# A change to a kernel

A Trainium2 kernel in raw Bass. Each change is traced through the code before it is run; then its result is given, and at the end why.

## The inputs

From the reference program:

~~~python
kernel_name = 'mk_vit_tower_cls_d1_tok_img512_r4_8c1fb7'
~~~

The reference program's inputs, by name, type and shape:

~~~text
x: float32 [32, 1, 128, 128]
cls_tok: float32 [1, 1, 128]
L0_tok_W1_w: float32 [128, 256]
L0_tok_W1_b: float32 [128]
L0_tok_W1_sw: float32 [128, 256]
L0_tok_W1_sb: float32 [128]
L0_tok_W2_w: float32 [128, 256]
L0_tok_W2_b: float32 [128]
L0_tok_W2_sw: float32 [128, 256]
L0_tok_W2_sb: float32 [128]
L0_tok_W3_w: float32 [128, 128]
L0_tok_W3_b: float32 [128]
L0_tok_eps_in1: float32 [256]
L0_tok_eps_out1: float32 [128]
L0_tok_eps_in2: float32 [256]
L0_tok_eps_out2: float32 [128]
L0_attn_Wq: float32 [128, 128]
L0_attn_bq: float32 [128]
L0_attn_Wk: float32 [128, 128]
L0_attn_bk: float32 [128]
L0_attn_Wv: float32 [128, 128]
L0_attn_bv: float32 [128]
L0_attn_Wo: float32 [128, 128]
L0_attn_bo: float32 [128]
L0_attn_rel_k: float32 [137, 16]
L0_attn_rel_v: float32 [137, 16]
L0_ffn_Wr: float32 [8, 128]
L0_ffn_br: float32 [8]
L0_ffn_W1: float32 [8, 128, 256]
L0_ffn_b1: float32 [8, 256]
L0_ffn_W2: float32 [8, 256, 128]
L0_ffn_b2: float32 [8, 128]
~~~

## The kernel

This version passes the check below. Parts that the changes do not touch are left out, as marked.

~~~python
from contextlib import ExitStack
import numpy as np
import concourse.bass as bass
from concourse import mybir
ALU = mybir.AluOpType
ACT = mybir.ActivationFunctionType
AX_X = mybir.AxisListType.X
F32 = mybir.dt.float32
F32R = mybir.dt.float32r
P = 128
IMG = 32
NPATCH = 64
PAIRS = IMG // 2
TOK = IMG * NPATCH
C = 128
PIX = 256
H, HD = 8, 16
PJ = H // 2
HALF = P // 2
QC = NPATCH + 1
# ... lines 21 to 24 left out
TPB = BLK // P
MAX_REL = 68
SCALE = 1.0 / float(np.sqrt(C))
EPS = 1e-5
ALL = TOK + IMG
# ... lines 30 to 33 left out
AHEAD = 4
K_ID, K_PE, K_E8, K_VM, K_E8T = 0, 128, 256, 384, 512
K_PM, K_HP, K_KP, K_PR, K_PRIO = 640, 644, 646, 648, 664
K_ALL = 672
V_B1, V_SB1, V_EO1, V_B2, V_SB2, V_EO2, V_BQ, V_BK, V_BV, V_FB1 = 0, 1, 2, 3, 4, 5, 6, 7, 8, 9
NVEC = V_FB1 + E * FH // P
M_W3, M_WR, M_RK, M_RV, M_XC = 0, 128, 136, 265, 330
M_ALL = 331
IN_BANKS = (6, 7, 0, 1)
Y_BANKS = (3, 5, 4, 5)
OP_BANKS = (1, 2, 3, 5)
REL_BANKS = (4, 5, 6, 0)
CLS = 128 + M_ALL
def constants():
    p = np.arange(P)[:, None]
    c = np.arange(P)[None, :]
    k = np.zeros((P, K_ALL), np.float32)
    k[:, K_ID:K_ID + P] = p == c
    pos = np.arange(NPATCH, dtype=np.float32)[:, None]
    div = np.exp(np.arange(0, C, 2, dtype=np.float32) * np.float32(-np.log(10000.0) / C))
    ang = pos * div
    pe = np.stack([np.sin(ang), np.cos(ang)], axis=-1).reshape(NPATCH, C)
    k[:, K_PE:K_PE + C] = np.concatenate([pe, pe], axis=0)
    k[:, K_E8:K_E8 + P] = p // HD == c % H
# ... lines 58 to 61 left out
    k[:, K_KP:K_KP + 2] = p // NPATCH == np.arange(2)
# ... lines 63 to 65 left out
def vit_kernel(nc, consts, x, cls_tok, W1_w, W1_b, W1_sw, W1_sb, W2_w, W2_b, W2_sw, W2_sb, W3_w, W3_b,
               eps_in1, eps_out1, eps_in2, eps_out2, Wq, bq, Wk, bk, Wv, bv, Wo, bo, rel_k, rel_v,
               Wr, br, fW1, fb1, fW2, fb2, out):
    with ExitStack() as ctx:
        def sb(name, cols, parts=P):
            return ctx.enter_context(nc.sbuf_tensor(name, [parts, cols], F32))
        def sem(name):
            return ctx.enter_context(nc.semaphore(name))
        banks = ctx.enter_context(nc.psum_tensor("banks", [P, 8 * 512], F32))
        bank = [banks[:, 512 * i:512 * (i + 1)] for i in range(8)]
        kc = sb("kc", K_ALL)
        ident = kc[:, K_ID:K_ID + P]
        region_c = sb("region_c", PJ * IMG * QC)
        PT = region_c[:, :].rearrange("p (j b q) -> p j b q", j=PJ, b=IMG)
        gate = region_c[:, 2 * TOK:3 * TOK]
        region_d = sb("region_d", 2 * 2 * ALL)
        QP = region_d[:, 0:2 * TOK].rearrange("p (j b q) -> p j b q", j=2, b=IMG)
# ... lines 83 to 91 left out
        QT = sb("QT", ALL)
        xn2T = QT
# ... lines 94 to 97 left out
        region_e = sb("region_e", 4 * 520)
        xi = region_e
        tc_ = region_e
        SP = [region_e[:, 520 * i:520 * i + 520] for i in range(4)]
# ... lines 102 to 110 left out
        ST = [stb[:, 0:512], stb[:, 512:1024]]
# ... lines 112 to 146 left out
        kcq = sb("kcq", NPATCH)
        vcq = sb("vcq", NPATCH)
        Sc = sb("Sc", PAIRS * H)
        cx = sb("cx", 2 * QC)
        p0d = sb("p0d", 4 * NPATCH)
        sml = sb("sml", 16)
        p0x = sb("p0x", IMG)
        ptt = sb("ptt", NPATCH)
        top = sb("top", 2 * H)
# ... lines 156 to 167 left out
        region_a = early.enter_context(nc.sbuf_tensor("region_a", [P, 8192], F32))
        xraw = region_a[:, 0:4096].rearrange("p (s n) -> p s n", s=2)
        xperm = region_a[:, 4096:8192]
        A2 = region_a[:, :].rearrange("p (j b q) -> p j b q", j=PJ, b=IMG)
        region_b = early.enter_context(nc.sbuf_tensor("region_b", [P, 4096], F32))
        xT = region_b[:, :].rearrange("p (r t) -> p r t", r=2)
        KM = region_b[:, :].rearrange("p (t s) -> p t s", s=2)
        early.close()
        w1_sb = sb("w1_sb", E * FH)
        w2_all = sb("w2_all", E * 2 * C)
        w2_sb = w2_all[:, :].rearrange("p (e s d) -> p e s d", e=E, s=2)
        w1_hi, w1_lo, x_hi, x_lo = (ctx.enter_context(nc.sbuf_tensor(n, [P, w], F32R)) for n, w in (
            ("w1_hi", E * FH), ("w1_lo", E * FH), ("x_hi", ALL), ("x_lo", ALL)))
        names = """d_const d_rows d_bias d_w1 d_w2 d_x0 d_x1 d_x2 d_small d_rel d_rvd d_attn d_ffn d_fw1 d_out d_out2 w1hi_ok w1_split
        xlo_ok xloD_ok xhi_ok vec_ps vecs_ok eo_act ei_act wn_ok wnT_ps wnT_okA wnT_ok cls_n misc_ps misc_ok nb_ok d_w0
# ... lines 183 to 189 stand in the diff
        S = {n: sem(n) for n in names}
        def chain(eng, name):
            n = [0]
            def link(ins):
                n[0] += 1
                ins.then_inc(S[name], 1)
                eng.wait_ge(S[name], n[0])
            return link
        UNITS = [(e, blk, s) for blk in range(5) for e in range(2) for s in range(2)]
# ... lines 199 to 203 left out
            return i - 3 if i < 12 else 0 if i < 14 else i - 5 if i < 18 else i - 3
        def out_expert(e, g):
            n = 5 * e + g
            return n if n < AHEAD else n + 7
        def groups(e):
            return LAST if e == E - 1 else GROUPS
        def out_base(c):
            return AHEAD + 2 + c
        def out_done(u):
# ... lines 213 to 218 stand in the diff
        relk8 = rel_k.unsqueeze(1)
        relv8 = rel_v.unsqueeze(1)
        @block.sync
        def _(sp_):
            xv = x.rearrange("(s b) o (i r) w -> s (b o i) (r w)", s=2, i=8)
            for half in range(2):
                sp_.dma_start(xraw[:, 0, half * 1024:(half + 1) * 1024],
                              xv[0, :, half * 1024:(half + 1) * 1024]).then_inc(S[f"d_x{half}"], 16)
            for r, b in ((V_EO1, eps_out1), (V_EO2, eps_out2), (V_B1, W1_b), (V_SB1, W1_sb), (V_B2, W2_b),
                         (V_SB2, W2_sb)):
                sp_.dma_start(rows[r:r + 1, :], b.unsqueeze(0)).then_inc(S["d_rows"], 16)
            for i, w in enumerate((W2_w, W2_sw)):
                sp_.dma_start(wprep[:, 2 + i, :], w).then_inc(S["d_w2"], 16)
            sp_.dma_start(xraw[:, 1, :], xv[1]).then_inc(S["d_x2"], 16)
            for i, w in enumerate((Wq, Wk, Wv, Wo)):
                sp_.dma_start(wqkvo[:, i * C:(i + 1) * C], w).then_inc(S["d_attn"], 16)
            for par in range(2):
                src = bass.AP(tensor=rel_v.tensor, offset=rel_v.offset + 5 * HD, ap=[[HD, NPATCH], [1, QC * HD]])
                sp_.dma_start(region_d[NPATCH * par:NPATCH * par + NPATCH, 3072:3072 + QC * HD], src).then_inc(S["d_rvd"], 16)
# ... lines 238 to 251 stand in the diff
            for g, tiles in enumerate(LAST[1:], 1):
                sp_.wait_ge(S["acc_ok"], out_done(out_expert(E - 1, g)))
                tt = slice(tiles[0], tiles[-1] + 1)
                for f in range(2):
                    sp_.dma_start(oq[f][:, tt, :], acc[32 * f:32 * f + 32, tt, :]).then_inc(S["d_out"], 16)
            sp_.wait_ge(S["d_out"], 16 * 2 * (len(LAST) - 1))
        @block.gpsimd
        def _(pool):
# ... lines 260 to 282 left out
            g.tensor_tensor(clsn[0:1, 2:3], clsn[0:1, 1:2], mhalf[0:1, 0:1], ALU.pow).then_inc(S["rstd_c"], 1)
            bb = [P, BLK // NPATCH, NPATCH]
# ... lines 285 to 288 left out
            def class_key(n):
                b = slice(n * BLK, (n + 1) * BLK)
# ... lines 291 to 297 left out
                g.tensor_tensor(tc_[:, b].rearrange("p (b q) -> p b q", q=NPATCH),
                                QT[:, b].rearrange("p (b q) -> p b q", q=NPATCH),
# ... lines 300 to 305 left out
            for n in range(NBLK):
                hv = h0[:, n * BLK:(n + 1) * BLK].rearrange("p (t c) -> p t c", c=C)
                ins = g.tensor_tensor(hv, hv, bob[:, :].unsqueeze(1).to_broadcast([P, TPB, C]), ALU.add)
            ins.then_inc(S["h0o_ok"], 1)
            g.memset(lg[:, PAIRS * E:NT * E], 0.0).then_inc(S["lz_ok"], 1)
            g.tensor_tensor(clsr[0:IMG, :], clsr[0:IMG, :], bob[0:IMG, :], ALU.add).then_inc(S["cb_ok"], 1)
            def difference(p):
                o = slice(8 * (p % 2), 8 * (p % 2) + 8)
                pool.wait_ge(S["top_ok"], p + 1)
                if p >= 4:
                    pool.wait_ge(S["pc_ok"], p - 3)
                g.tensor_tensor(SP[p % 4][:, 512:520], ntop[:, o], nSc[:, p * H:(p + 1) * H], ALU.subtract)\
                    .then_inc(S["dc_ok"], 1)
            def normalised(p):
                pool.wait_ge(S["r_ok"], p + 1)
                e_, r_ = SP[p % 4], rsum[:, 8 * (p % 2):8 * (p % 2) + 8]
                js = PJ if p < PAIRS - 1 else PJ // 2
                ev = e_[:, 0:P * js].rearrange("p (j s k) -> p j s k", j=js, s=2)
                rv = r_[:, 0:2 * js].rearrange("p (j s) -> p j s", j=js).unsqueeze(3).to_broadcast([P, js, 2, NPATCH])
                g.tensor_tensor(ev, ev, rv, ALU.mult).then_inc(S["pn_ok"], 1)
                g.tensor_tensor(PcA[:, p * H:(p + 1) * H], e_[:, 512:520], r_, ALU.mult).then_inc(S["pc_ok"], 1)
            def repeat(u):
                pool.wait_ge(S["pc_ok"], 2 * u + 2)
                if u >= 2:
                    pool.wait_ge(S["pcT_ps"], u - 1)
                g.tensor_copy(pc_rep[:, 2 * (u % 2):2 * (u % 2) + 2, :, :].rearrange("p r h d -> p (r h) d"),
                              PcA[:, 16 * u:16 * u + 16].unsqueeze(2).to_broadcast([P, 16, HD]))\
                    .then_inc(S["rep_ok"], 1)
# ... lines 334 to 342 left out
            def deviation2(n):
                m, w = (P, TPB) if n < NBLK else (IMG, 1)
                t = slice(n * TPB, n * TPB + w)
# ... lines 346 to 357 left out
        def _(act):
# ... lines 359 to 364 left out
            def evac_xT(t):
                act.wait_ge(S["xT_ps"], t + 1)
                s, r, jh = t // 4, (t // 2) % 2, t % 2
                dst = xT[:, r, s * 1024:(s + 1) * 1024].rearrange("p (m g j) -> p g m j", g=2, j=4)[:, jh]
                a.activation(dst, bank[t % 2][:, :].rearrange("p (j m) -> p m j", j=4), ACT.Copy)\
                    .then_inc(S["xT_evA"], 1)
            def mish(n):
                b = slice(n * BLK, (n + 1) * BLK)
# ... lines 373 to 376 left out
            def root_sign(i):
                b = slice(i * PIX, (i + 1) * PIX)
# ... lines 379 to 404 left out
            def evac_xn(n):
                b = slice(n * BLK, (n + 1) * BLK)
                act.wait_ge(S["xnT_ps"], n + 1)
                a.activation(xnT[:, b], bank[2 + n % 2][:, :], ACT.Copy).then_inc(S["xnT_ok"], 1)
            def evac_qk(n):
                b = slice(n * BLK, (n + 1) * BLK)
                act.wait_ge(S["q_ps"], n + 1)
                a.activation(QT[:, b], bank[6][:, :], ACT.Identity, bias=vecs[:, V_BQ:V_BQ + 1])\
# ... lines 413 to 416 left out
            def evac_v(n):
# ... lines 418 to 420 left out
                for b2 in range(2):
                    for s in range(2):
                        last = a.activation(
                            VBD[NPATCH * s:NPATCH * (s + 1), 8 * n + b2:8 * n + 8:2, :]
                            .rearrange("p r (j s d) -> p r j s d", s=2, d=HD)[:, :, :, s],
                            bank[n % 2][NPATCH * b2:NPATCH * (b2 + 1), :]
# ... lines 427 to 436 left out
            for i in range(8):
                act.wait_ge(S["a2_ps"], i + 1)
                a.activation(A2[:, 0:2, :, 8 * i:8 * i + 8].rearrange("p j b q -> p (j b) q"),
                             bank[a2_bank(i, 0)].rearrange("p (q m) -> p m q", q=8), ACT.Copy)\
                    .then_inc(S["a2_evA"], 1)
                if i == 1:
                    act.wait_ge(S["q0z_ok"], 1)
                    a.activation(q0w[:, 24:32], kc[:, K_E8:K_E8 + H], ACT.Copy, scale=clsv[:, 0:1])\
                        .then_inc(S["q0_ok"], 1)
                    a.activation(q0r, kc[:, K_E8:K_E8 + 32], ACT.Copy, scale=clsv[:, 0:1]).then_inc(S["q0_ok"], 1)
            for i in range(1, PAIRS + 1):
                if i == 4:
                    act.wait_ge(S["cx_ok"], 1)
                    a.activation(cx[:, :], cx[:, :], ACT.Exp, scale=SCALE).then_inc(S["cexp_ok"], 1)
                p = i - 1
                act.wait_ge(S["top_ok"], p + 1)
                if p >= 4:
                    act.wait_ge(S["pt_ps"], p - 3)
# ... lines 455 to 469 stand in the diff
            def evac_x2(n):
                m = BLK if n < NBLK else IMG
                act.wait_ge(S["x2T_ps"], n + 1)
                a.activation(x_hi[:, n * BLK:n * BLK + m], bank[7][:, 0:m], ACT.Copy).then_inc(S["xhi_ok"], 1)
                a.activation(xn2T[:, n * BLK:n * BLK + m], bank[7][:, 0:m], ACT.Copy).then_inc(S["x2T_ok"], 1)
            def gelu(i):
                e, blk, s = UNITS[i]
                act.wait_ge(S["h_ps"], i + 1)
# ... lines 478 to 482 left out
            def norm2(n):
# ... lines 484 to 487 left out
                for i in range(TPB if n < NBLK else 1):
                    t = n * TPB + i
                    last = a.activation(ST[n % 2][0:m, i * C:(i + 1) * C], KT[0:m, t * C:(t + 1) * C], ACT.Identity,
                                        bias=nmr[0:m, t:t + 1], scale=rstd[0:m, t:t + 1])
# ... lines 492 to 511 left out
            a.activation(lg[:, :], lg[:, :], ACT.Exp).then_inc(S["lexp_ok"], 1)
# ... lines 513 to 523 left out
            for g, tiles in enumerate(LAST[1:], 1):
                act.wait_ge(S["acc_ok"], out_done(out_expert(E - 1, g)))
                tt = slice(tiles[0], tiles[-1] + 1)
# ... lines 527 to 530 left out
        def _(dve):
            v = nc.vector
            link = chain(dve, "dve_c")
            def mark(ins):
                marks[0] += 1
                ins.then_inc(S["dve_m"], 1)
                return marks[0]
# ... lines 538 to 546 left out
            def evac_xT(t):
                dve.wait_ge(S["xT_ps"], t + 1)
                s, r, jh = t // 4, (t // 2) % 2, t % 2
                dst = xT[:, r, s * 1024:(s + 1) * 1024].rearrange("p (m g j) -> p g m j", g=2, j=4)[:, jh]
                v.tensor_copy(dst, bank[t % 2][:, :].rearrange("p (j m) -> p m j", j=4)).then_inc(S["xT_evD"], 1)
# ... lines 552 to 560 left out
            for w in range(2):
# ... lines 562 to 569 left out
                v.tensor_tensor(wn[:, w, :], wn[:, w, :], wprep[:, 2 * w, :], ALU.add).then_inc(S["wn_ok"], 1)
            link(v.tensor_tensor(nb[:, 2:4], vecs[:, V_SB1:V_SB2 + 1:3], eo[:, 6:8], ALU.mult))
            v.tensor_tensor(nb[:, 0:2], nb[:, 2:4], vecs[:, V_B1:V_B2 + 1:3], ALU.add).then_inc(S["nb_ok"], 1)
# ... lines 573 to 577 left out
            v.tensor_scalar(clsn[0:1, 1:2], mv[0:1, 1:2], EPS, None, ALU.add).then_inc(S["ve_c"], 1)
# ... lines 579 to 581 left out
            dve.wait_ge(S["rstd_c"], 1)
# ... lines 583 to 590 left out
            link(v.tensor_tensor(posb[:, :], posb[:, :], kc[:, K_PE:K_PE + C], ALU.add))
            def inner(n):
                b = slice(n * BLK, (n + 1) * BLK)
                dve.wait_ge(S["in_ps"], n + 1)
                dve.wait_ge(S["gate_ok"], n + 1)
                v.scalar_tensor_tensor(xi[:, b], bank[IN_BANKS[n]][:, :], nb[:, 1:2], gate[:, b], op0=ALU.add,
                                       op1=ALU.mult).then_inc(S["xi_ok"], 1)
            def embed(n):
                b = slice(n * BLK, (n + 1) * BLK)
                dve.wait_ge(S["y_ps"], n + 1)
                v.tensor_tensor(h0[:, b].rearrange("p (t c) -> p t c", c=C),
                                bank[Y_BANKS[n]][:, :].rearrange("p (t c) -> p t c", c=C),
                                posb[:, :].unsqueeze(1).to_broadcast([P, TPB, C]), ALU.add)\
# ... lines 604 to 606 left out
            def moments(src, n, w, m, done):
                for t in range(n * TPB, n * TPB + w):
                    last = v.bn_stats(stats[0:m, 6 * t:6 * t + 6], src[0:m, t * C:(t + 1) * C])
# ... lines 610 to 613 left out
                both = mv[0:m, 2 * n * TPB:2 * (n * TPB + w)].rearrange("p (t s) -> p t s", s=2)
                if done == "ve2_ok" and n < 3:
                    v.tensor_scalar(nmr[0:m, n * TPB:n * TPB + w], both[:, :, 0], -1.0, None, ALU.mult)\
                        .then_inc(S["nm_ok"], 1)
                v.tensor_scalar(ve[0:m, n * TPB:n * TPB + w], both[:, :, 1],
                                EPS, None, ALU.add).then_inc(S[done], 1)
            def normalise(src, n, w, m, wait, done, read, count):
# ... lines 621 to 623 left out
                for i in range(w):
                    t = n * TPB + i
                    last = v.tensor_scalar(ST[n % 2][0:m, i * C:(i + 1) * C], src[0:m, t * C:(t + 1) * C],
                                           mv[0:m, 2 * t:2 * t + 1], rstd[0:m, t:t + 1], ALU.subtract, ALU.mult)
                last.then_inc(S[done], 1)
            def masked_queries(n):
                b = slice(n * BLK, (n + 1) * BLK)
                dve.wait_ge(S["QT_ok"], n + 1)
                for j in range(2):
                    last = v.tensor_scalar(QPf[:, j, b], QT[:, b], kc[:, K_PM + j:K_PM + j + 1], None, ALU.mult)
                last.then_inc(S["QP_ok"], 1)
            def masked_keys(n):
                b = slice(n * BLK, (n + 1) * BLK)
                dve.wait_ge(S["KT_ok"], n + 1)
                for s in range(2):
                    last = v.tensor_scalar(KM[:, b, s], KT[:, b], kc[:, K_HP + s:K_HP + s + 1], None, ALU.mult)
# ... lines 640 to 648 left out
            link(v.tensor_tensor(clsv[:, 0:2], bank[2][:, CLS:CLS + 2], vecs[:, V_BQ:V_BK + 1], ALU.add))
            link(v.tensor_copy(clsv[:, 2:3], bank[2][:, CLS + 2:CLS + 3]))
            link(v.tensor_tensor(clsv[:, 3:4], clsv[:, 1:2], relkT[:, 64:65], ALU.add))
            link(v.tensor_tensor(clsv[:, 4:5], clsv[:, 3:4], clsv[:, 0:1], ALU.mult))
            v.tensor_tensor(clsv[:, 5:6], clsv[:, 2:3], relvT[:, 64:65], ALU.add).then_inc(S["clsv_ok"], 1)
            v.tensor_scalar(kcq[:, :], misc[:, M_RK + 63:M_RK - 1:-1], clsv[:, 1:2], None, ALU.add)\
                .then_inc(S["kcq_ok"], 1)
            v.tensor_scalar(vcq[:, :], misc[:, M_RV + 63:M_RV - 1:-1], clsv[:, 2:3], None, ALU.add)
# ... lines 657 to 674 left out
            masked_keys(3)
            def red(g):
                dve.wait_ge(S["tcT_ps"], g + 1)
                v.tensor_reduce(Sc[:, g * 32:g * 32 + 32], bank[4 + g][:, :].rearrange("p (m d) -> p m d", d=HD), axis=AX_X,
                                op=ALU.add).then_inc(S["tc_red"], 1)
            for i in range(8):
                dve.wait_ge(S["a2_ps"], i + 1)
                v.tensor_copy(A2[:, 2:4, :, 8 * i:8 * i + 8].rearrange("p j b q -> p (j b) q"),
                              bank[a2_bank(i, 1)].rearrange("p (q m) -> p m q", q=8))\
# ... lines 684 to 711 stand in the diff
                        dve.wait_ge(S["e_ok"], p - 1)
                        dve.wait_ge(S["dc_ok"], p - 1)
                    v.scalar_tensor_tensor(ntop[:, o], top[:, o], -SCALE, nSc[:, p * H:(p + 1) * H], op0=ALU.mult,
                                           op1=ALU.min).then_inc(S["top_ok"], 1)
                if r is not None:
                    after(total)
                    if r >= 2:
# ... lines 719 to 729 stand in the diff
                              bank[4 + p % 2][:, :].rearrange("p (j b q) -> p j b q", j=PJ, b=2)).then_inc(S["pt_ok"], 1)
            cv = cx[:, :].rearrange("p (b k) -> p b k", b=2)
            m2, c00, r2 = sml[:, 2:4], sml[:, 4:5], sml[:, 6:8]
            def class_scores():
                dve.wait_ge(S["c0_ps"], 1)
                cps = bank[7][:, 0:P].rearrange("p (b k) -> p b k", b=2)
                v.tensor_copy(c00, bank[7][:, P:P + 1])
                link(v.tensor_reduce(m2, cps, axis=AX_X, op=ALU.max))
                link(v.tensor_scalar(m2, m2, c00, None, ALU.max))
                v.tensor_tensor(cv[:, :, 0:NPATCH], cps, m2.unsqueeze(2).to_broadcast([P, 2, NPATCH]), ALU.subtract)
                v.tensor_scalar(cv[:, :, NPATCH], m2, -1.0, c00, ALU.mult, ALU.add).then_inc(S["cx_ok"], 1)
            def class_probs():
                dve.wait_ge(S["cexp_ok"], 1)
                link(v.tensor_reduce(r2, cv, axis=AX_X, op=ALU.add))
                link(v.reciprocal(sml[:, 8:10], r2))
                v.tensor_tensor(p0d[:, :].rearrange("p (b s k) -> p b s k", b=2, s=2),
                                cv[:, :, 0:NPATCH].unsqueeze(2).to_broadcast([P, 2, 2, NPATCH]),
                                sml[:, 8:10].unsqueeze(2).unsqueeze(3).to_broadcast([P, 2, 2, NPATCH]), ALU.mult)
                link(v.tensor_tensor(sml[:, 10:12], cv[:, :, NPATCH], sml[:, 8:10], ALU.mult))
# ... lines 749 to 752 left out
            def class_turned():
                dve.wait_ge(S["p0T_ps"], 1)
                for b2 in range(2):
                    pv = bank[6][:, b2 * P:(b2 + 1) * P].rearrange("p (r j s) -> p r j s", r=PAIRS, j=PJ)
                    tv = ptt[:, :].rearrange("p (r j) -> p r j", j=PJ)
                    link(v.tensor_scalar(tv, pv[:, :, :, 1], kc[:, K_KP + 1:K_KP + 2], None, ALU.mult))
                    last = v.scalar_tensor_tensor(PT[:, :, b2:IMG:2, NPATCH].rearrange("p j r -> p r j"),
                                                  pv[:, :, :, 0], kc[:, K_KP:K_KP + 1], tv, op0=ALU.mult,
                                                  op1=ALU.add)
# ... lines 762 to 768 stand in the diff
            def outputs(u):
                dve.wait_ge(S["w1_ps"], u + 1)
                o = bank[6 + u % 2][:, 0:4 * QC].rearrange("p (b q) -> p b q", b=4)
                dve.wait_ge(S["pcx_ok"], u + 1)
                v.scalar_tensor_tensor(OTq[:, :, 4 * u:4 * u + 4].rearrange("p q b -> p b q"), o[:, :, 0:NPATCH],
                                       vecs[:, V_BV:V_BV + 1], own(u), op0=ALU.add, op1=ALU.add)
                v.tensor_copy(OTc[:, 4 * u:4 * u + 4], o[:, :, NPATCH]).then_inc(S["w1_ev"], 1)
            def own(u):
                return tmpx[:, 256 * (u % 2):256 * (u % 2) + 256].rearrange("p (b q) -> p b q", q=NPATCH)
            def class_key(u):
                if u == 0:
                    dve.wait_ge(S["cb_ok"], 1)
# ... lines 781 to 792 stand in the diff
                    ev = SP[(PAIRS - 1) % 4][:, P * js:512].rearrange("p (j s k) -> p j s k", j=js, s=2)
                    rv = rsum[:, 8 * ((PAIRS - 1) % 2) + 2 * js:8 * ((PAIRS - 1) % 2) + 8]\
                        .rearrange("p (j s) -> p j s", j=js).unsqueeze(3).to_broadcast([P, js, 2, NPATCH])
                    v.tensor_tensor(ev, ev, rv, ALU.mult).then_inc(S["half_ok"], 1)
                if 3 <= p < PAIRS + 3:
                    probs(p - 3)
                if p == 2:
                    class_scores()
# ... lines 801 to 806 left out
            dve.wait_ge(S["w1_ev"], 8)
            def attended(n):
                dve.wait_ge(S["w2_ps"], n + 1)
                o = OT[:, n * BLK:(n + 1) * BLK]
                v.tensor_tensor(o, bank[REL_BANKS[n]][:, :], o, ALU.add).then_inc(S["o_ok"], 1)
            def attended_class():
                dve.wait_ge(S["w2_ps"], 5)
                link(v.scalar_tensor_tensor(OTc[:, :], bank[4][:, 0:IMG], vecs[:, V_BV:V_BV + 1], OTc[:, :],
                                            op0=ALU.add, op1=ALU.add))
                v.scalar_tensor_tensor(OTc[:, :], bank[4][:, IMG:2 * IMG], clsv[:, 5:6], OTc[:, :], op0=ALU.mult,
                                       op1=ALU.add).then_inc(S["oc_ok"], 1)
            def residual(n):
                if n < NBLK:
                    dve.wait_ge(S["d_h0q"], 64)
                    dve.wait_ge(S["op_ps"], n + 1)
                    b = slice(n * BLK, (n + 1) * BLK)
                    v.tensor_tensor(KT[:, b], bank[OP_BANKS[n]][:, :], h0[:, b], ALU.add)\
# ... lines 824 to 829 left out
            def low(n):
                b = slice(n * BLK, n * BLK + (BLK if n < NBLK else IMG))
# ... lines 832 to 850 left out
            v.tensor_tensor(KT[0:IMG, TOK:TOK + C], bank[6][0:IMG, 0:C], clsr[0:IMG, :], ALU.add)\
# ... lines 852 to 871 left out
            v.tensor_tensor(lv[:, 0:PAIRS, :], lp[:, 0:PAIRS, :],
                            brb[:, :].unsqueeze(1).to_broadcast([P, PAIRS, E]), ALU.add)
            link(v.tensor_tensor(lv[0:IMG, PAIRS, :], lp[0:IMG, PAIRS, :], brb[0:IMG, :], ALU.add))
            link(v.tensor_reduce(m1, lv, axis=AX_X, op=ALU.max))
            v.tensor_tensor(lv, lv, over(m1), ALU.subtract).then_inc(S["lg_ok"], 1)
            dve.wait_ge(S["lexp_ok"], 1)
            link(v.tensor_reduce(m1, lv, axis=AX_X, op=ALU.add))
            link(v.reciprocal(rs_[:, NT:2 * NT], m1))
            link(v.tensor_tensor(ra, lv, over(rs_[:, NT:2 * NT]), ALU.mult))
            link(v.tensor_reduce(m1, ra, axis=AX_X, op=ALU.max))
            link(v.tensor_tensor(rb, ra, over(m1), ALU.is_equal))
            link(v.tensor_tensor(rb, rb, prio, ALU.mult))
            link(v.tensor_reduce(m1, rb, axis=AX_X, op=ALU.max))
            link(v.tensor_tensor(rb, rb, over(m1), ALU.is_equal))
            link(v.scalar_tensor_tensor(rc, rb, -2.0, ra, op0=ALU.mult, op1=ALU.add))
            link(v.tensor_reduce(m1, rc, axis=AX_X, op=ALU.max))
            link(v.tensor_tensor(rc, rc, over(m1), ALU.is_equal))
            link(v.tensor_tensor(rc, rc, prio, ALU.mult))
            link(v.tensor_reduce(m1, rc, axis=AX_X, op=ALU.max))
            link(v.tensor_tensor(rc, rc, over(m1), ALU.is_equal))
            link(v.tensor_tensor(rd, rb, rc, ALU.add))
            v.tensor_tensor(cb, ra, rd, ALU.mult).then_inc(S["comb_ok"], 1)
            accv = KT[:, 0:TOK].rearrange("p (g c d) -> p g c d", g=4, c=4)
            def base(u):
                dve.wait_ge(S["base_ps"], 1 + u // 4)
                dve.wait_ge(S["acc_ok"], AHEAD)
                if u < 4:
                    v.tensor_tensor(accv[:, :, u], bank[out_bank(out_base(u))].rearrange("p (g d) -> p g d", g=4),
                                    accv[:, :, u], ALU.add).then_inc(S["acc_ok"], 1)
                else:
                    v.tensor_tensor(acc[0:IMG, PAIRS, :], bank[out_bank(out_base(u))][0:IMG, 0:C], acc[0:IMG, PAIRS, :],
                                    ALU.add).then_inc(S["acc_ok"], 1)
            for e in range(E):
                for g, tiles in enumerate(groups(e)):
# ... lines 906 to 914 left out
                    elif g >= AHEAD:
                        dve.wait_ge(S["acc_ok"], AHEAD + 5)
                    for i, t in enumerate(tiles):
                        m = P if t < PAIRS else IMG
                        last = v.scalar_tensor_tensor(acc[0:m, t, :], bank[out_bank(u)][0:m, i * C:(i + 1) * C],
                                                      comb[0:m, t, e:e + 1], acc[0:m, t, :],
                                                      op0=ALU.mult, op1=ALU.add)
                    last.then_inc(S["acc_ok"], 1)
        @block.tensor
        def _(pe):
            t_ = nc.tensor
            def mm(o, l, r, start=True, stop=True):
                return t_.matmul(o, l, r, start=start, stop=stop)
            def patches(t):
# ... lines 929 to 932 left out
                for j in range(4):
                    src = (2 * s + r) * 1024 + (4 * jh + j) * P
                    last = t_.transpose(bank[t % 2][:, j * P:(j + 1) * P], xperm[:, src:src + P], ident)
                last.then_inc(S["xT_ps"], 1)
            def embed1(w, n):
                b = slice(n * BLK, (n + 1) * BLK)
# ... lines 939 to 944 left out
                mm(o[:, :], WnT[:, w, 0, :], xT[:, 0, b], True, False)
                mm(o[:, :], WnT[:, w, 1, :], xT[:, 1, b], False, True)\
                    .then_inc(S["g_ps" if w == 0 else "in_ps"], 1)
            def keep_warm(times, spare=7):
                for _ in range(times):
                    mm(bank[spare][:, 0:P], ident, ident)
            pe.wait_ge(S["d_const"], 16)
            keep_warm(2)
# ... lines 953 to 956 left out
            t_.transpose(bank[2][:, 0:NVEC], rows[0:NVEC, :], ident[0:NVEC, 0:NVEC]).then_inc(S["vec_ps"], 1)
            keep_warm(5)
            for t in range(2, 4):
                patches(t)
            def turn_weights(w):
                pe.wait_ge(S["wn_ok"], w + 1)
                for r in range(2):
                    last = t_.transpose(bank[3][:, (2 * w + r) * P:(2 * w + r + 1) * P],
                                        wn[:, w, r * P:(r + 1) * P], ident)
                last.then_inc(S["wnT_ps"], 1)
            turn_weights(0)
            keep_warm(2)
# ... lines 969 to 980 left out
            t_.transpose(o[:, M_W3:M_W3 + C], w3[:, :], ident)
            t_.transpose(o[:, M_WR:M_WR + E], wr[0:E, :], ident[0:E, 0:E])
            t_.transpose(o[:, M_RK:M_RK + P], rel_rows[:, 0:C], ident)
            t_.transpose(o[:, M_RK + P:M_RK + P + 1], rel_rows[0:1, C:2 * C], ident[0:1, 0:1])
            t_.transpose(o[:, M_RV:M_RV + 65], rel_rows[0:65, 2 * C:3 * C], ident[0:65, 0:65])
            t_.transpose(o[:, M_XC:M_XC + 1], clsn[0:1, :], ident[0:1, 0:1]).then_inc(S["misc_ps"], 1)
# ... lines 987 to 990 left out
            def embed3(n):
# ... lines 992 to 996 left out
                for i in range(TPB):
                    t = n * TPB + i
                    last = mm(bank[Y_BANKS[n]][:, i * C:(i + 1) * C], xi[:, t * P:(t + 1) * P], W3T)
                last.then_inc(S["y_ps"], 1)
            def turn1(n):
# ... lines 1002 to 1008 left out
                for i in range(TPB):
                    last = t_.transpose(bank[2 + n % 2][:, i * P:(i + 1) * P], ST[n % 2][:, i * C:(i + 1) * C], ident)
                last.then_inc(S["xnT_ps"], 1)
            def queries_keys(n):
                b = slice(n * BLK, (n + 1) * BLK)
# ... lines 1014 to 1016 left out
                mm(bank[6][:, :], wq, xnT[:, b]).then_inc(S["q_ps"], 1)
                if n:
                    pe.wait_ge(S["KT_ok"], n)
                mm(bank[7][:, :], wk, xnT[:, b]).then_inc(S["k_ps"], 1)
            def values_of(n):
# ... lines 1022 to 1026 left out
                for i in range(TPB):
                    t = n * TPB + i
                    last = mm(bank[n % 2][:, i * C:(i + 1) * C], xnT[:, t * P:(t + 1) * P], wv)
# ... lines 1030 to 1032 left out
            mm(bank[2][:, CLS:CLS + 1], wq, xcT)
            mm(bank[2][:, CLS + 1:CLS + 2], wk, xcT)
            mm(bank[2][:, CLS + 2:CLS + 3], wv, xcT).then_inc(S["cls_ps"], 1)
# ... lines 1036 to 1054 left out
            def turn_cls(n):
                pe.wait_ge(S["tc_ok"], n + 1)
                for i in range(TPB):
                    t = n * TPB + i
                    last = t_.transpose(bank[4 + n][:, i * P:(i + 1) * P], tc_[:, t * P:(t + 1) * P], ident)
                last.then_inc(S["tcT_ps"], 1)
            pe.wait_ge(S["h0_ok"], 3)
            keep_warm(3, spare=4)
# ... lines 1063 to 1065 left out
            for i in range(8):
                if i >= 2:
                    pe.wait_ge(S["a2_evA"], i - 1)
                    pe.wait_ge(S["a2_evD"], i - 1)
                elif i == 1:
                    pe.wait_ge(S["VBD_ok"], 4)
                for q8 in range(8):
                    q = 8 * i + q8
                    for g in range(2):
                        r = slice(HALF * g, HALF * (g + 1))
                        last = mm(bank[a2_bank(i, g)][:, q8 * HALF:(q8 + 1) * HALF],
                                  relk_bd[r, 2 * (64 - q):2 * (64 - q) + P], QP[r, :, :, q])
                last.then_inc(S["a2_ps"], 1)
                if i == 3:
                    pe.wait_ge(S["h0_ok"], 4)
                    pe.wait_ge(S["KT_ok"], 4)
                if i >= 4:
                    turn_cls(i - 4)
            def scores(p):
                if p == 0:
# ... lines 1086 to 1111 stand in the diff
                    pe.wait_ge(S["tc_red"], 4)
                for g in range(4):
                    r = 4 * g + i
                    mm(bank[7][32 * g:32 * g + 32, 0:P], q0w[:, 24 - H * i:56 - H * i], KT[:, r * P:(r + 1) * P],
                       i == 0, False)
            def turn_probs(p):
                pe.wait_ge(S["pn_ok"], p + 1)
                if p == PAIRS - 1:
                    pe.wait_ge(S["half_ok"], 1)
                if p >= 2:
                    pe.wait_ge(S["pt_ok"], p - 1)
                elif p == 0:
                    pe.wait_ge(S["tc_red"], 2)
                for j in range(PJ):
                    last = t_.transpose(bank[4 + p % 2][:, j * P:(j + 1) * P], SP[p % 4][:, j * P:(j + 1) * P], ident)
                last.then_inc(S["pt_ps"], 1)
            def values(p):
                u = p // 2
                pe.wait_ge(S["pt_ok"], p + 1)
                if p == 0:
# ... lines 1132 to 1137 stand in the diff
                    for j in range(PJ):
                        last = mm(bank[6 + u % 2][32 * j:32 * j + 32, c0:c0 + QC], VBD[:, im, 32 * j:32 * j + 32],
                                  PT[:, j, im, :])
                if p % 2 == 1:
# ... lines 1142 to 1157 stand in the diff
                    class_products(2 * p)
                    class_products(2 * p + 1)
                if p == 1:
                    for g in range(4):
                        mm(bank[7][32 * g:32 * g + 32, 0:P], q0r,
                           relkT[:, 65:129].unsqueeze(1).to_broadcast([P, 2, NPATCH]), False, True)
                    mm(bank[7][:, P:P + 1], kc[:, K_E8:K_E8 + P], clsv[:, 4:5]).then_inc(S["c0_ps"], 1)
                if p == 4:
                    pe.wait_ge(S["p0d_ok"], 1)
                    for b2 in range(2):
# ... lines 1168 to 1178 stand in the diff
                    values(p - 5)
            pe.wait_ge(S["pt_ok"], PAIRS)
            def relative(n, part):
                if n == 2:
                    pe.wait_ge(S["w1_ev"], 8)
                if n == 3:
                    pe.wait_ge(S["pcx_ok"], 8)
                for i in part:
                    q = 16 * n + i
                    for j in range(PJ):
                        last = mm(bank[REL_BANKS[n]][32 * j:32 * j + 32, i * IMG:(i + 1) * IMG],
# ... lines 1190 to 1192 left out
            def relative_class():
                mm(bank[4][:, IMG:2 * IMG], kc[:, K_E8T:K_E8T + P], p0x[:, :])
                for j in range(PJ):
                    last = mm(bank[4][32 * j:32 * j + 32, 0:IMG], RVBD[:, 32 * NPATCH:32 * NPATCH + 32],
                              PT[:, j, :, NPATCH])
                last.then_inc(S["w2_ps"], 1)
            def project(n):
                pe.wait_ge(S["o_ok"], n + 1)
                if n == 0:
                    pe.wait_ge(S["pcx_ok"], 8)
                for i in range(TPB):
                    t = n * TPB + i
                    last = mm(bank[OP_BANKS[n]][:, i * C:(i + 1) * C], OT[:, t * P:(t + 1) * P], wo)
                last.then_inc(S["op_ps"], 1)
            def turn2(n):
# ... lines 1208 to 1210 left out
                for i in range(TPB if n < 4 else 1):
                    m = P if n < 4 else IMG
                    last = t_.transpose(bank[7][:, i * P:i * P + m], ST[n % 2][0:m, i * C:(i + 1) * C], ident[0:m, 0:m])
                last.then_inc(S["x2T_ps"], 1)
            def up(e, blk):
                for s in range(2):
# ... lines 1217 to 1219 left out
                    w = slice(e * FH + s * P, e * FH + (s + 1) * P)
                    t = slice(blk * FB, (blk + 1) * FB)
                    o = bank[h_bank(i)][:, 0:FB]
                    mm(o, w1_hi[:, w], x_hi[:, t], True, False)
                    mm(o, w1_lo[:, w], x_hi[:, t], False, False)
                    mm(o, w1_hi[:, w], x_lo[:, t], False, True).then_inc(S["h_ps"], 1)
            def router(n):
                pe.wait_ge(S["x2T_ok"], n + 1)
                for t in range(4 * n, 4 * n + TPB if n < NBLK else NT):
                    m = P if t < PAIRS else IMG
                    last = mm(bank[4][0:m, 256 + t * E:256 + (t + 1) * E], xn2T[:, t * P:t * P + m], WrT)
                last.then_inc(S["lg_ps"], 1)
            early, late = range(0, 8), range(8, 16)
            def filled(n, part):
                for i in range(part[0], part[-1] + 1, 4):
                    relative(n, range(i, i + 4))
                    keep_warm(1, spare=3)
# ... lines 1237 to 1249 left out
            keep_warm(2, spare=1)
            project(3)
            pe.wait_ge(S["oc_ok"], 1)
            mm(bank[6][0:IMG, 0:C], OTc[:, :], wo).then_inc(S["opc_ps"], 1)
# ... lines 1254 to 1281 left out
            def down(e, g):
# ... lines 1283 to 1288 left out
                for i, t in enumerate(tiles):
                    m = P if t < PAIRS else IMG
                    for s in range(2):
                        last = mm(bank[out_bank(u)][0:m, i * C:(i + 1) * C], HB[:, e % 2, s, t * P:t * P + m],
                                  w2_sb[:, e, s, :], s == 0, s == 1)
                last.then_inc(S["y2_ps"], 1)
            def base(c, g, m=P):
                r = slice(32 * c, 32 * c + E)
                o = bank[out_bank(out_base(c))][0:m, g * P:(g + 1) * P] if g < 4 else bank[out_bank(out_base(4))][0:m, 0:C]
                return mm(o, combT[r, g * P:g * P + m], b2s[r, :])
# ... lines 1299 to 1309 left out
            for g in range(4):
                t_.transpose(bank[out_bank(AHEAD)][:, g * P:(g + 1) * P], combP[:, g * P:(g + 1) * P], ident)
            t_.transpose(bank[out_bank(AHEAD + 1)][0:IMG, 0:IMG], combP[0:IMG, 4 * P:4 * P + IMG], ident[0:IMG, 0:IMG])\
# ... lines 1313 to 1333 left out
_NAMES = ['x', 'cls_tok'] + ['L0_tok_' + n for n in (
    'W1_w', 'W1_b', 'W1_sw', 'W1_sb', 'W2_w', 'W2_b', 'W2_sw', 'W2_sb', 'W3_w', 'W3_b', 'eps_in1', 'eps_out1',
    'eps_in2', 'eps_out2')] + ['L0_attn_' + n for n in (
        'Wq', 'bq', 'Wk', 'bk', 'Wv', 'bv', 'Wo', 'bo', 'rel_k', 'rel_v')] + ['L0_ffn_' + n for n in (
            'Wr', 'br', 'W1', 'b1', 'W2', 'b2')]
# ... lines 1339 to 1353 left out
~~~

## The check

Each version is built for the chip and then run in the instruction-level simulator with its race detector on. The run must end, and the outputs must be finite and agree with the reference within bounds. A version can fail by a data race, a semaphore race, a deadlock, NaN or inf, wrong values, a read of memory that it has not written, or a refusal by the build. The simulator fills memory that was never written with NaN and refuses most reads of bytes that still belong to an earlier tile.

## Change 1, to the kernel above

~~~diff
--- before.py
+++ after.py
@@ -183,7 +183,7 @@
         d_cls d_w3 xperm_ok xT_ps xT_evA xT_evD g_ps gate_ok  in_ps xi_ok y_ps h0_ok ve_ok
         rstd_ok xn_ok xnT_ps xnT_ok vz_ok q_ps k_ps v_ps QT_ok KT_ok QP_ok KM_ok VBD_ok cls_ps clsv_ok a2_ps
         a2_evA a2_evD kcq_ok tc_ok q0z_ok q0_ok tcT_ps tc_red c0_ps cx_ok cexp_ok p0d_ok p0T_ps ptc_ok pc_m ve_c
-        rstd_c s1_ps st_ok s_ps top_ok dc_ok e_ok r_ok half_ok pn_ok pc_ok pt_ps pt_ok w1_ps w1_ev rep_ok pcT_ps pcx_ok
+        rstd_c s_ps eh_ok ef_ok top_ok dc_ok e_ok r_ok half_ok pn_ok pc_ok pt_ps pt_ok w1_ps w1_ev rep_ok pcT_ps pcx_ok
         w2_ps o_ok oc_ok op_ps opc_ps h1_ok h1a_ok h1c_ok ve2_ok rstd2_ok xn2_ok x2T_ps x2T_ok  lg_ps
         lg_ok lexp_ok comb_ok cT_ps cT_ok base_ps acc_ok h_ps gelu_ok y2_ps cz_ok lz_ok cb_ok xn2D_ok h0o_ok d_h0s d_h0q nm_ok nmr_ok relkb_ok dve_c dve_m act_c
         pool_c""".split()
@@ -213,6 +213,8 @@
             return u + 1 if u < AHEAD else u - 1
         def out_bank(u):
             return 4 + u % 4
+        def score_bank(p, g):
+            return 2 * (p % 2) + g
         def a2_bank(i, g):
             return (2 if i % 2 == 0 else 0) + g
         block = ctx.enter_context(nc.Block())
@@ -238,14 +240,14 @@
             ov = out.rearrange("(r b) t c -> b t r c", b=2)
             oq = out[:, 1:QC, :].rearrange("b (t f) c -> f b t c", f=4)
             sp_.wait_ge(S["h0o_ok"], 1)
-            sp_.wait_ge(S["st_ok"], 5)
+            sp_.wait_ge(S["top_ok"], 5)
             for b2 in range(2):
                 sp_.dma_start(ov[b2, 1:QC, :, :], h0v[64 * b2:64 * b2 + 64, :, :]).then_inc(S["d_h0s"], 16)
             sp_.wait_ge(S["d_h0s"], 32)
-            sp_.wait_ge(S["st_ok"], 10)
+            sp_.wait_ge(S["top_ok"], 10)
             for f in range(4):
                 sp_.dma_start(h0v[32 * f:32 * f + 32, :, :], oq[f]).then_inc(S["d_h0q"], 16)
-            sp_.wait_ge(S["st_ok"], PAIRS)
+            sp_.wait_ge(S["s_ps"], 2 * PAIRS)
             sp_.dma_start(w1_sb[:, :].rearrange("p (e h) -> p e h", e=E), fW1.rearrange("e d h -> d e h"))\
                 .then_inc(S["d_fw1"], 16)
             sp_.dma_start(w2_sb, fW2.rearrange("e (s h) d -> h e s d", s=2)).then_inc(S["d_ffn"], 16)
@@ -455,15 +457,19 @@
                     act.wait_ge(S["pc_ok"], p - 3)
                 if p >= 2:
                     act.wait_ge(S["r_ok"], p - 1)
+                if p % 2 == 1:
+                    act.wait_ge(S["dc_ok"], p + 1)
+                    both = region_e[:, :].rearrange("p (n c) -> p n c", n=4)[:, (p - 1) % 4:(p - 1) % 4 + 2, 512:520]
+                    a.activation(both, both, ACT.Exp).then_inc(S["e_ok"], 1)
                 o = 8 * (p % 2)
-                src = bank[2 + p % 2][:, :].rearrange("p (j k s) -> p j s k", j=PJ, s=2)
+                src = [bank[score_bank(p, g)][:, 0:256].rearrange("p (j k s) -> p j s k", j=2, s=2) for g in range(2)]
                 dst = SP[p % 4][:, 0:512].rearrange("p (j s k) -> p j s k", j=PJ, s=2)
                 for h in range(H):
-                    last = a.activation(dst[:, h // 2, h % 2], src[:, h // 2, h % 2], ACT.Exp, scale=SCALE,
+                    last = a.activation(dst[:, h // 2, h % 2], src[h // 4][:, h // 2 % 2, h % 2], ACT.Exp, scale=SCALE,
                                         bias=ntop[:, o + h:o + h + 1], accum_out=esum[:, o + h:o + h + 1])
-                act.wait_ge(S["dc_ok"], p + 1)
-                last = a.activation(SP[p % 4][:, 512:520], SP[p % 4][:, 512:520], ACT.Exp)
-                last.then_inc(S["e_ok"], 1)
+                    if h == 3:
+                        last.then_inc(S["eh_ok"], 1)
+                last.then_inc(S["e_ok" if p % 2 == 1 else "ef_ok"], 1)
             a.preload_act_table_set("gelu_and_others")
             act.wait_ge(S["d_fw1"], 16)
             a.activation(w1_hi[:, :], w1_sb[:, :], ACT.Copy).then_inc(S["w1hi_ok"], 1)
@@ -684,28 +690,18 @@
                     .then_inc(S["a2_evD"], 1)
                 if 4 <= i < 7:
                     red(i - 4)
-            def add(p):
-                dve.wait_ge(S["s1_ps"], p + 1)
-                if p == 0:
-                    dve.wait_ge(S["a2_evA"], 8)
-                    dve.wait_ge(S["a2_evD"], 8)
-                if p >= 2:
-                    dve.wait_ge(S["s_ps"], p - 1)
-                v.tensor_tensor(ST[p % 2].rearrange("p (g j m) -> p g j m", g=2, j=2),
-                                banks[:, 0:1024].rearrange("p (g h j m) -> p g h j m", g=2, h=2, j=2)[:, :, 0],
-                                A2[:, :, 2 * p:2 * p + 2, :].rearrange("p (g j) b q -> p g j (b q)", g=2), ALU.add)\
-                    .then_inc(S["st_ok"], 1)
-            def softmax(p, r, new, u):
+            def softmax(p, r, u):
                 if r is not None:
                     q = slice(8 * (r % 2), 8 * (r % 2) + 8)
                     dve.wait_ge(S["e_ok"], r + 1)
                     total = mark(v.tensor_tensor(esum[:, q], esum[:, q], SP[r % 4][:, 512:520], ALU.add))
                 if p is not None:
                     o = slice(8 * (p % 2), 8 * (p % 2) + 8)
-                    dve.wait_ge(S["s_ps"], p + 1)
-                    most = mark(v.tensor_reduce(top[:, o].rearrange("p (j s) -> p j s", j=PJ),
-                                                bank[2 + p % 2][:, :].rearrange("p (j k s) -> p j s k", j=PJ, s=2),
-                                                axis=AX_X, op=ALU.max))
+                    for g in range(2):
+                        dve.wait_ge(S["s_ps"], 2 * p + g + 1)
+                        most = mark(v.tensor_reduce(top[:, o][:, 4 * g:4 * g + 4].rearrange("p (j s) -> p j s", j=2),
+                                                    bank[score_bank(p, g)][:, 0:256]
+                                                    .rearrange("p (j k s) -> p j s k", j=2, s=2), axis=AX_X, op=ALU.max))
                 if p is not None:
                     after(most)
                     if p >= 2:
@@ -719,11 +715,7 @@
                         dve.wait_ge(S["pc_ok"], r - 1)
                     v.reciprocal(rsum[:, q], esum[:, q]).then_inc(S["r_ok"], 1)
                 if u is not None:
-                    if new is not None:
-                        dve.wait_ge(S["s1_ps"], new + 1)
                     class_key(u)
-                if new is not None:
-                    add(new)
             def probs(p):
                 dve.wait_ge(S["pt_ps"], p + 1)
                 v.tensor_copy(PT[:, :, 2 * p:2 * p + 2, 0:NPATCH],
@@ -762,7 +754,6 @@
                     if b2 == 0:
                         link(last)
                 last.then_inc(S["ptc_ok"], 1)
-            add(0)
             red(3)
             dve.wait_ge(S["tc_red"], 4)
             link(v.tensor_scalar(nSc[:, :], Sc[:, :], -SCALE, None, ALU.mult))
@@ -781,12 +772,12 @@
                 dve.wait_ge(S["pcT_ps"], u + 1)
                 if u >= 2:
                     dve.wait_ge(S["w1_ev"], u - 1)
-                v.tensor_tensor(own(u), bank[u % 2][:, 256:512].rearrange("p (b q) -> p b q", q=NPATCH),
+                v.tensor_tensor(own(u), bank[6 + (u + 1) % 2][:, 0:256].rearrange("p (b q) -> p b q", q=NPATCH),
                                 vcq[:, :].unsqueeze(1).to_broadcast([P, 4, NPATCH]), ALU.mult)\
                     .then_inc(S["pcx_ok"], 1)
             for p in range(PAIRS + 6):
                 softmax(p if p < PAIRS else None, p - 2 if 0 <= p - 2 < PAIRS else None,
-                        p + 1 if p + 1 < PAIRS else None, (p - 5) // 2 if 5 <= p < 20 and p % 2 == 1 else None)
+                        (p - 6) // 2 if 6 <= p and p % 2 == 0 else None)
                 if p == PAIRS + 1:
                     dve.wait_ge(S["r_ok"], PAIRS)
                     js = PJ // 2
@@ -1086,26 +1077,25 @@
                     pe.wait_ge(S["a2_evA"], 8)
                     pe.wait_ge(S["a2_evD"], 8)
                     pe.wait_ge(S["KM_ok"], 4)
-                else:
-                    pe.wait_ge(S["st_ok"], p)
-                if p >= 6 and p % 2 == 0:
-                    turn_pc((p - 6) // 2)
-                for b2 in range(2):
-                    im = 2 * p + b2
-                    for g in range(2):
-                        r = slice(HALF * g, HALF * (g + 1))
-                        o = bank[g][:, 0:256].rearrange("p (j b q) -> p j b q", j=2, b=2)
-                        last = mm(o[:, :, b2, :],
-                                  KM[r, im * NPATCH:(im + 1) * NPATCH, :].rearrange("p t s -> p (t s)"), QP[r, :, im, :])
-                last.then_inc(S["s1_ps"], 1)
-            def turn_scores(p):
-                pe.wait_ge(S["st_ok"], p + 1)
-                if p >= 2:
-                    pe.wait_ge(S["top_ok"], p - 1)
-                    pe.wait_ge(S["e_ok"], p - 1)
-                for j in range(PJ):
-                    last = t_.transpose(bank[2 + p % 2][:, j * P:(j + 1) * P], ST[p % 2][:, j * P:(j + 1) * P], ident)
-                last.then_inc(S["s_ps"], 1)
+                for g in range(2):
+                    s = bank[score_bank(p, g)]
+                    r = slice(HALF * g, HALF * (g + 1))
+                    if p >= 2:
+                        pe.wait_ge(S["top_ok"], p - 1)
+                        if g == 0:
+                            pe.wait_ge(S["eh_ok"], p - 1)
+                        else:
+                            pe.wait_ge(S["e_ok" if p % 2 == 1 else "ef_ok"], p - 1 if p % 2 == 1 else p // 2)
+                    for j in range(2):
+                        t_.matmul(s[:, j * P:(j + 1) * P],
+                                  A2[:, 2 * g + j, 2 * p:2 * p + 2, :].rearrange("p b q -> p (b q)"), ident,
+                                  start=j == 0, stop=False, is_transpose=True)
+                    for j in range(2):
+                        for b2 in range(2):
+                            im = 2 * p + b2
+                            last = mm(s[HALF * b2:HALF * b2 + HALF, j * P:(j + 1) * P], QP[r, j, im, :],
+                                      KM[r, im * NPATCH:(im + 1) * NPATCH, :].rearrange("p t s -> p (t s)"), False, j == 1)
+                    last.then_inc(S["s_ps"], 1)
             def class_products(i):
                 if i == 0:
                     pe.wait_ge(S["q0_ok"], 2)
@@ -1132,6 +1122,8 @@
                     pe.wait_ge(S["ptc_ok"], 1)
                 if u >= 2:
                     pe.wait_ge(S["w1_ev"], u - 1)
+                if u >= 1:
+                    pe.wait_ge(S["pcx_ok"], u)
                 for b2 in range(2):
                     im = 2 * p + b2
                     c0 = (im % 4) * QC
@@ -1142,16 +1134,18 @@
                     last.then_inc(S["w1_ps"], 1)
             def turn_pc(u):
                 pe.wait_ge(S["rep_ok"], u + 1)
-                if u >= 2:
-                    pe.wait_ge(S["pcx_ok"], u - 1)
+                if u == 0:
+                    pe.wait_ge(S["cx_ok"], 1)
+                else:
+                    pe.wait_ge(S["w1_ev"], u)
                 for i in range(2):
-                    last = t_.transpose(bank[u % 2][:, 256 + i * P:256 + (i + 1) * P],
+                    last = t_.transpose(bank[6 + (u + 1) % 2][:, i * P:(i + 1) * P],
                                         pc_rep[:, 2 * (u % 2) + i, :, :].rearrange("p h d -> p (h d)"), ident)
                 last.then_inc(S["pcT_ps"], 1)
             scores(0)
             for p in range(PAIRS + 5):
-                if p < PAIRS:
-                    turn_scores(p)
+                if 6 <= p and p % 2 == 0:
+                    turn_pc((p - 6) // 2)
                 if p + 1 < PAIRS:
                     scores(p + 1)
                 if p < 2:
@@ -1168,11 +1162,8 @@
                         last = t_.transpose(bank[6][:, b2 * P:(b2 + 1) * P], p0d[:, b2 * P:(b2 + 1) * P], ident)
                     last.then_inc(S["p0T_ps"], 1)
                 if PAIRS <= p < PAIRS + 2:
-                    if p == PAIRS:
-                        pe.wait_ge(S["pcx_ok"], 5)
-                    keep_warm(5 if p == PAIRS else 3, spare=0)
-                if p >= PAIRS - 1 and p % 2 == 1:
-                    turn_pc((p - 5) // 2)
+                    pe.wait_ge(S["pt_ok"], p - 4)
+                    keep_warm(5 if p == PAIRS else 3, spare=4 + (p - 3) % 2)
                 if 0 <= p - 3 < PAIRS:
                     turn_probs(p - 3)
                 if p >= 5:
~~~

### Trace

1. Hunks in order.
 - Semaphores: `s1_ps`, `st_ok` go; `eh_ok`, `ef_ok` come (two for two).
 - `score_bank(p, g)` gives banks 0-3.
 - Sync: three `st_ok` waits become `top_ok` 5, `top_ok` 10 and `s_ps` 32.
 - Scalar: the exp of columns 512:520 is done once per pair on odd p; the eight exps read two half banks; `eh_ok`, `ef_ok` and `e_ok` are split.
 - Vector: `add` goes, the max is taken in two reduces, and `class_key` moves to even p and banks 6/7.
 - Tensor: `turn_scores` goes; `scores` transposes A2 into the bank and accumulates q·k there; `values` and `turn_pc` get new waits; `keep_warm` changes its bank.

2. Score layout. Before, `KM` was stationary and `QP` moving, giving [(k s), (j b q)]; A2 was added and the sum transposed. Now A2[:, 2g+j, 2p:2p+2, :] has 128 contiguous columns; its transpose is [(b q), (k s)]. `mm(s[HALF*b2:..., j*P:(j+1)*P], QP[r, j, im, :], KM[...])` has K=64, M=64, N=128 and gives query rows of image b2 against (k s) columns. The layouts match. The exps use `src[h // 4][:, h // 2 % 2, h % 2]`: head 5 gives g=1, j=0, s=1, which is the old index h//2=2, s=1. The reduce writes top columns 4g..4g+3 as (j s), also the old order.

3. Do the written bits carry the sum? The j=0 transpose has start=True and clears the bank's bits on all four quadrants, then sets columns 0:128. The j=1 transpose has start=False, finds clear bits and overwrites. The Trainium skill's PSUM page says that an fp32 transpose sets its bits, unlike a bf16 or fp8 one; every operand here is F32. The four matmuls with start False therefore add. Nothing else on the tensor queue touches this bank between them. `stop` is never true for j=0, but that page gives `last_mm` no effect. The numbers hold.

4. Could row tiles collide in one bank? Bank g gets full-height transposes and then only row half g; b2=0 and b2=1 are different quadrants. Row half 0 and row half 1 never share a bank, and a full-height transpose shares rows with either half. Matmuls start and complete in program order. No conflict shows.

5. Reuse of score banks, p>=2. `top_ok` ≥ p-1 says that Vector has read both banks of p-2, because `after(most)` waits for the later mark. g=0 waits `eh_ok` ≥ p-1: one increment per trip at h==3, so p=2 needs 1, from trip 0. g=1, p=2 waits `ef_ok` ≥ 1, from trip 0; p=14 waits 7, given by trips 0,2,..,12. g=1, p=3 waits `e_ok` ≥ 2; trip 1 gives 1 at `both` and 2 at h=7. p=15 waits 14, reached at the end of trip 13. All exact.

6. `e_ok` on the Vector side. r even waits r+1: the `both` exp of trip r+1 brings the count to r+1 and follows trip r's eight exps on Scalar's strict FIFO. r odd waits r+1, the last exp of trip r. The total is 16, and r=15 needs 16. `both` selects slots (p-1)%4 and the next: 0,1 or 2,3, columns 512:520, after `dc_ok` ≥ p+1. Is the esum slot safe? `r_ok` ≥ p-1 still guards it.

7. Does the earlier `dc_ok` wait close a cycle? Scalar trip p odd needs difference(p), which needs `top_ok` p+1 (Vector trip p) and `pc_ok` p-3, coming from `r_ok` p-3 (Vector trip p-2). Vector trip p+1 then needs `e_ok` p. Each edge goes back to an earlier trip, except `top_ok` p+1, which Vector raises in trip p without needing Scalar trip p. Pool's calling loop is left out; the functions' own waits give no cycle.

8. Score data before first read. `scores(0)` waits `a2_evA` 8, `a2_evD` 8 and `KM_ok` 4, which complete A2 and KM and free banks 0-3 of the a2 products. `add(0)`'s waits went with its A2 read; Tensor is now the only reader and has them.

9. Overlay of region_a and region_b by the weights: Sync waits `s_ps` 2*PAIRS = 32. Two increments per p over 16 trips make 32, so every A2 and KM read is done before `w1_sb` is loaded. `top_ok` 5 and 10 are reached by trips 4 and 9; the h0 store and reload keep `h0o_ok` and `d_h0s`.

10. Probability transposes in banks 6/7. `turn_pc(u)` runs at Tensor p=2u+6, u=0..7 for p=6..20. `class_key(u)` runs at Vector p=2u+6, also u=0..7 up to 20 of 21. Both use bank 6+(u+1)%2, columns 0:256.
 - u=0: bank 7 held the class scores; `cx_ok` 1 comes after Vector's last read of it.
 - u=1: bank 6 held values of unit 0; `w1_ev` 1 says they were read.
 - u=7: bank 6, `w1_ev` 7, covers unit 6.
 - `values` of unit 1 (bank 7) waits `pcx_ok` 1, so class_key(0) has read it; unit 7 waits 7.

11. Deadlock over these waits? At Tensor p=8, `turn_pc(1)` needs `outputs(0)`, which needs `w1_ps` 1 (values(1), Tensor p=6) and `pcx_ok` 1. The calls of `outputs` are left out; eight calls inside 22 trips fit p=2u+7 at the latest if regularly spaced. Vector trip 7 needs scores(7) (Tensor p=6) and turn_probs(4) (Tensor p=7), both before Tensor p=8. class_key(u) at Vector 2u+6 needs Tensor to pass 2u+5: values(2u) needs `pcx_ok` u (Vector 2u+4), and scores(2u+6) needs `top_ok` 2u+5 (Vector 2u+4). No cycle.

12. `own(u)` has two slots. class_key(2), trip 10, waits `w1_ev` 1, so outputs(0) has read slot 0.

13. `keep_warm` at p=16: bank 5, `pt_ok` ≥ 12, so probs(11), the bank's last reader, is done. p=17: bank 4, `pt_ok` ≥ 13 covers probs(12). The next transposes into those banks are 13 and 14, behind them in queue order.

14. Tail. Bank 3 is warmed after `pt_ok` 16, which follows Vector's sight of `e_ok` 16. Bank 0 for relative(3) waits `pcx_ok` 8; bank 6 for relative(2) waits `w1_ev` 8, after class_key(7). Lines 1237 to 1249 are left out.

15. Weighing: no fault was found. The riskiest new access is the accumulation onto transposed A2, closed by start=j==0 with fp32 transposes; next is bank 6/7 sharing, closed by `w1_ev` ≥ u and `pcx_ok` ≥ u. The remaining doubt lies in the unseen `outputs` calls and in how the build takes `is_transpose` with start=False. The forecast is a pass.

Verdict before the run: it passes the check (chance of passing: 84 in 100).

### Result

The version passed the check. It also gave the right result on a Trainium2 chip.

## Why change 1 passed

A near version failed with a data race:

~~~text
PsumBankConflict: PSUM bank conflict (core 0): PE WRITE(banks) and the earlier PE WRITE(banks) both use PSUM bank 1, partitions 0-31, and nothing orders them: the earlier instruction is PE instruction #279 and engine PE is only synchronized with PE instructions through #270. PSUM collision: two Tensor Engine matmuls from different row tiles (stationary operands at SBUF partitions 0 and 32, tiling mode 32x64) write the same PSUM bank quadrant (partitions 0-63 and 0-63) without ordering. The PE array runs different row tiles of one tiling mode concurrently; on trn2 this is NRT error 1004 (PSUM_COLLISION) at 4 or more fp32 columns per matmul and silently wrong sums at 1-2 columns.
[cut]
~~~

From that version to this one (the hunks that bear on the fault; 8 others are left out):

~~~diff
--- before.py
+++ after.py
@@ -44,5 +44,4 @@
 OP_BANKS = (1, 2, 3, 5)
 REL_BANKS = (4, 5, 6, 0)
-S_BANKS = (1, 2, 3)
 CLS = 128 + M_ALL
 def constants():
@@ -215,4 +214,6 @@
         def out_bank(u):
             return 4 + u % 4
+        def score_bank(p, g):
+            return 2 * (p % 2) + g
         def a2_bank(i, g):
             return (2 if i % 2 == 0 else 0) + g
@@ -1071,22 +1074,27 @@
                     turn_cls(i - 4)
             def scores(p):
-                s = bank[S_BANKS[p % 3]]
                 if p == 0:
                     pe.wait_ge(S["a2_evA"], 8)
                     pe.wait_ge(S["a2_evD"], 8)
                     pe.wait_ge(S["KM_ok"], 4)
-                elif p >= 3:
-                    pe.wait_ge(S["top_ok"], p - 2)
-                    pe.wait_ge(S["e_ok"], p - 2)
-                for j in range(PJ):
-                    t_.matmul(s[:, j * P:(j + 1) * P], A2[:, j, 2 * p:2 * p + 2, :].rearrange("p b q -> p (b q)"), ident,
-                              start=j == 0, stop=False, is_transpose=True)
-                for b2 in range(2):
-                    t = slice((2 * p + b2) * NPATCH, (2 * p + b2 + 1) * NPATCH)
-                    for j in range(PJ):
-                        r = slice(32 * j, 32 * j + 32)
-                        last = mm(s[HALF * b2:HALF * b2 + HALF, j * P:(j + 1) * P], QT[r, t],
-                                  KM[r, t, :].rearrange("p t s -> p (t s)"), False, j == PJ - 1)
-                last.then_inc(S["s_ps"], 1)
+                for g in range(2):
+                    s = bank[score_bank(p, g)]
+                    r = slice(HALF * g, HALF * (g + 1))
+                    if p >= 2:
+                        pe.wait_ge(S["top_ok"], p - 1)
+                        if g == 0:
+                            pe.wait_ge(S["eh_ok"], p - 1)
+                        else:
+                            pe.wait_ge(S["e_ok" if p % 2 == 1 else "ef_ok"], p - 1 if p % 2 == 1 else p // 2)
+                    for j in range(2):
+                        t_.matmul(s[:, j * P:(j + 1) * P],
+                                  A2[:, 2 * g + j, 2 * p:2 * p + 2, :].rearrange("p b q -> p (b q)"), ident,
+                                  start=j == 0, stop=False, is_transpose=True)
+                    for j in range(2):
+                        for b2 in range(2):
+                            im = 2 * p + b2
+                            last = mm(s[HALF * b2:HALF * b2 + HALF, j * P:(j + 1) * P], QP[r, j, im, :],
+                                      KM[r, im * NPATCH:(im + 1) * NPATCH, :].rearrange("p t s -> p (t s)"), False, j == 1)
+                    last.then_inc(S["s_ps"], 1)
             def class_products(i):
                 if i == 0:
~~~

The change could most easily break in `scores`, where per-head-group matmuls with fewer than 128 rows accumulate into a PSUM bank. The rule comes from the message and the Trainium skill's PSUM page: different row tiles of one tiling mode must not write the same bank and quadrant unordered.

The near version put all four row groups, `r = slice(32 * j, 32 * j + 32)`, into one `s = bank[S_BANKS[p % 3]]`. The message reports bank 1, which is `S_BANKS[0]`. It names stationary operands at partitions 0 and 32 in mode 32x64, with outputs on partitions 0-63. That fits `QT[r, t]` for j=0 and j=1 at b2=0; the exact p is likely 0. The two heads' groups use different columns, which does not help.

Here the stationary operand is `QP[r, j, im, :]` with `r = slice(HALF * g, HALF * (g + 1))`, and the target is `bank[score_bank(p, g)]`, where `score_bank` is `2 * (p % 2) + g`. Row half 0 therefore writes banks 0 and 2, and row half 1 writes banks 1 and 3. Within one bank, j=0 and j=1 use the same row half, and the 128-row transposes overlap it.

The version passed in the simulator and gave the right result on the chip.

The trace in hindsight. Step 4 decided it: "Row half 0 and row half 1 never share a bank". Its added ground, that matmuls "start and complete in program order", would not have cleared the near version; the separate banks carry the case. Recounts hold: `s_ps` 2×16 = 32, `ef_ok` 7 at p=14, `e_ok` 14 at p=15, `keep_warm` banks 5 and 4.

Step 7 left out Pool's calling loop, step 11 guessed the spacing of the `outputs` calls, and step 14 met left-out lines. The pass settles that the run ends and that the build takes `is_transpose` with start=False. The right result on the chip bears out the addition onto fp32 transposes argued in step 3.

To carry over. When matmuls with fewer than 128 rows are made to accumulate into a shared PSUM bank, list the start partition of each stationary operand against each bank and quadrant. Different row tiles of one tiling mode need different banks or quadrants, or a wait or an explicit drain between them, even at disjoint columns.
